# A change to a kernel

A Trainium2 kernel in raw Bass. Each change is traced through the code before it is run; then its result is given, and at the end why.

## The inputs

From the reference program:

~~~python
kernel_name = 'mk_xattn_ffn_d2_seqx_r8_2e4a65'
~~~

The reference program's inputs, by name, type and shape:

~~~text
x: float32 [16, 128, 128]
ctx_768: float32 [16, 128, 96]
L0_xattn_wq: float32 [128, 128]
L0_xattn_bq: float32 [128]
L0_xattn_wk: float32 [96, 128]
L0_xattn_bk: float32 [128]
L0_xattn_wv: float32 [96, 128]
L0_xattn_bv: float32 [128]
L0_xattn_wo: float32 [128, 128]
L0_xattn_bo: float32 [128]
L0_ffn_gate_w: float32 [8, 128]
L0_ffn_We: float32 [8, 128, 128]
L1_xattn_Wq: float32 [128, 1024]
L1_xattn_Wk: float32 [96, 1024]
L1_xattn_Wv: float32 [96, 1024]
L1_xattn_Wo: float32 [1024, 128]
L1_xattn_bo: float32 [128]
L1_xattn_q_down: float32 [128, 32]
L1_xattn_q_up: float32 [32, 1024]
L1_xattn_q_alpha: float32 [1]
L1_xattn_k_down: float32 [96, 32]
L1_xattn_k_up: float32 [32, 1024]
L1_xattn_k_alpha: float32 [1]
L1_xattn_v_down: float32 [96, 32]
L1_xattn_v_up: float32 [32, 1024]
L1_xattn_v_alpha: float32 [1]
L1_xattn_o_down: float32 [1024, 32]
L1_xattn_o_up: float32 [32, 128]
L1_xattn_o_alpha: float32 [1]
L1_xattn_Wk_ipa: float32 [96, 1024]
L1_xattn_Wv_ipa: float32 [96, 1024]
L1_ffn_router_w1: float32 [128, 128]
L1_ffn_router_w2: float32 [128, 16]
L1_ffn_w1: float32 [16, 128, 256]
L1_ffn_w2: float32 [16, 128, 256]
L1_ffn_w3: float32 [16, 256, 128]
~~~

## The kernel

This version passes the check below. Parts that the changes do not touch are left out, as marked.

~~~python
from contextlib import ExitStack
import concourse.bass as bass
from concourse import mybir
F32 = mybir.dt.float32
BF16 = mybir.dt.bfloat16
I32 = mybir.dt.int32
ALU = mybir.AluOpType
ACT = mybir.ActivationFunctionType
X = mybir.AxisListType.X
B, S, D = 16, 128, 128
C = 96
H = 16
D0 = D // H
D1 = 64
ID = H * D1
RANK = 32
IPA = 4
# ... lines 18 to 23 left out
CH = 4
NCH = H // CH
BANK = 512
def named(make, prefix, names):
    return type(prefix, (), {name: make(f"{prefix}_{name}") for name in names.split()})
def after(eng, sem, value):
    if not isinstance(value, int) or value >= 1:
        eng.wait_ge(sem, value)
def there(b):
    return not isinstance(b, int) or 0 <= b < B
def there_expert(e):
    return not isinstance(e, int) or e < E1
def pipelined(eng, body, before_last=None):
    for b in (-1, 0, 1):
        body(b, b % 2)
    with eng.Fori(0, (B - 4) // 4) as i:
        for k in range(4):
            body(i * 4 + (k + 2), k % 2)
    for b in (B - 2, B - 1, B):
        if b == B - 1 and before_last:
            before_last()
        body(b, b % 2)
def build_program(nc, T, out):
    with ExitStack() as ctx:
        def sb(name, shape, dt=F32):
# ... lines 49 to 60 stand in the diff
        ident_bf = sb("ident_bf", [128, 128], BF16)
        pick = sb("pick", [H, H, 128], BF16)
        minus_half = sb("minus_half", [128, B])
        x_all = sb("x_all", [128, B, D])
        ctx_all = sb("ctx_all", [128, B, C])
        stats = sb("stats", [128, B, 6])
        mv = sb("mv", [128, B, 2])
        veps = sb("veps", [128, B])
        rstd = sb("rstd", [128, B, 1])
# ... lines 70 to 89 left out
        early = Arena("early", 15872)
        late = Arena("late", 11776)
        wide = Arena("wide", 8192)
        ctx_in = sb("ctx_in", [128, 2, 128])
        xn = sb("xn", [128, 2, D])
        xT = sb("xT", [128, 2, 128])
        cT = sb("cT", [128, 2, 128])
        qT = sb("qT", [128, 2, 128])
        q_bf = sb("q_bf", [128, 2, 128], BF16)
# ... lines 99 to 111 stand in the diff
        pT = sb("pT", [128, 2, CH, 128])
        rsum = sb("rsum", [128, 2, H])
        o = wide.take([128, 2, ID])
        oT = wide.take([128, 2, 8, 128])
        attn1_slots = late.at
        wq0 = early.take([D, D])
        wk0 = early.take([C, D])
# ... lines 119 to 126 stand in the diff
        lower = sb("lower", [128, E0, E0])
        ys = early.take([128, 2, E0, D])
        ysum = sb("ysum", [128, 2, D])
        attn0_end, early.at = early.at, 0
        xn0 = early.take([128, B, D])
        xT0 = early.take([128, B, 128])
        lg = early.take([128, B, E0])
        beat = early.take([128, B, E0, E0])
        tie = early.take([128, B, E0, E0])
        nbeat = early.take([128, B, E0])
        top0 = early.take([128, B])
        ew = early.take([128, B, E0])
# ... lines 139 to 143 left out
        early.at = attn0_end
# ... lines 145 to 155 left out
        ipa_pT = sb("ipa_pT", [H * IPA + 1, 2, 128])
# ... lines 157 to 160 left out
        ext = late.take([C + RANK, 2, C])
# ... lines 162 to 187 left out
        xT4, hT4 = (kT[:, n, :, :].rearrange("p (n k) t -> p n k t", n=4) for n in range(2))
        oh = kT
# ... lines 190 to 193 left out
        ex_sum = sb("ex_sum", [128, 2, 1])
        top = sb("top", [128, 2, CAP])
        top_at = sb("top_at", [128, 2, CAP], mybir.dt.uint32)
        top_at_f = sb("top_at_f", [128, 2, CAP])
        slot_at = sb("slot_at", [128, B, EG])
# ... lines 199 to 210 stand in the diff
                            "smax maxed negT negT_sb score exp pv rsum o oTr0 oTr1 oT_sb proj x_new stats "
                            "ipa_score ipa_step ipa_sub ipa_exp ipa_p ipa_turn ipa_pT")
        R = named(sem, "r", "wide count xn tr xT hid h logit step ex turned slot")
        G = named(sem, "g", "xn row turned oh got xg")
        X1 = named(sem, "x", "w0 w1 w2 w3 gv silu h eo eo_act eo_dve")
        w_in = (X1.w0, X1.w1, X1.w2, X1.w3)
        Y = named(sem, "y", "sum x_new stored")
        turn_bank = [bank[n] for n in (0, 3, 4, 7)]
        def down_rows(n):
            return slice(0, RANK) if n == 0 else slice(C, C + RANK)
# ... lines 221 to 223 left out
        def engines_meet(eng, n):
            eng.drain().then_inc(phase_end, 1)
            eng.wait_ge(phase_end, 5 * n)
        def act_exp(act, Z, keys, width, b, j):
            act.wait_ge(Z.score, b * NCH + j + 1)
            after(act, Z.pv, b * NCH + j - 1)
            act.activation(pT[0:keys, j % 2, :, :], blocks(SCB[j % 2], keys), ACT.Exp,
                           scale=float(width) ** -0.5).then_inc(Z.exp, 1)
        def dve_max(dve, Z, f, j, column, keys):
            dve.wait_ge(Z.smax, f * NCH + j + 1)
            after(dve, Z.negT, f)
            dve.tensor_reduce(negmax[:, column:column + CH], blocks(MAXB)[:, :, 0:keys], X, ALU.max,
                              negate=True).then_inc(Z.maxed, 1)
        def dve_negmaxT(dve, Z, f, uf, to):
            dve.wait_ge(Z.negT, f + 1)
            dve.tensor_copy(negmaxT[0:H, uf, :], to[0:H, 0:128]).then_inc(Z.negT_sb, 1)
        def dve_xn(dve, Z, b, u):
            dve.tensor_scalar(xn[:, u, :], x_all[:, b, :], mv[:, b, 0:1], rstd[:, b, :],
                              ALU.subtract, ALU.mult).then_inc(Z.xn, 1)
        def dve_residual(dve, Z, t, add):
            dve.tensor_tensor(x_all[:, t, :], add, x_all[:, t, :], ALU.add).then_inc(Z.x_new, 1)
# ... lines 245 to 264 stand in the diff
        def experts(eng, first, body):
            first(0, 0, 0)
            with eng.Fori(0, EG - 1) as i:
                for q in range(4):
# ... lines 269 to 273 left out
        def eo_got(q, half, n):
            return bank[4 + 2 * (q % 2) + half][32 * n:32 * n + 32, 0:2 * D].rearrange("p (k d) -> p k d", k=2)
        def eo_rows(g, q, half, n):
            return eo_all[32 * q:32 * q + 32, :, :, :].rearrange("p (h k n) g d -> p h n g k d", h=2, k=2)[:, half, n, g, :, :]
        @block.sync
        def _(sp):
            def load(first, end, x_done, ctx_done):
# ... lines 281 to 296 stand in the diff
                sp.dma_start(w[0:rows, :], T["L1_xattn_" + name]).then_inc(got.attn1, 16)
            sp.dma_start(wo1[:, :, :], T["L1_xattn_Wo"].rearrange("(c p) n -> p c n", p=128)).then_inc(got.attn1, 16)
            sp.dma_start(ipa_v[H * IPA:H * IPA + 1, :, :], T["L1_xattn_bo"].rearrange("(a b n) -> a b n", a=1, b=1)
                         .broadcast_to((1, B, D))).then_inc(got.attn1, 16)
            for n, name in enumerate("qkvo"):
                sp.dma_start(alpha[:, n:n + 1], T[f"L1_xattn_{name}_alpha"].rearrange("(a n) -> a n", a=1)
                             .broadcast_to((128, 1))).then_inc(got.attn1, 16)
            for n, (name, rows) in enumerate((("q", D), ("k", C), ("v", C))):
                sp.dma_start(down[0:rows, n, :], T[f"L1_xattn_{name}_down"]).then_inc(got.attn1, 16)
                sp.dma_start((up_q[:, :], wk1[C:C + RANK, :], wv1[C:C + RANK, :])[n], T[f"L1_xattn_{name}_up"])\
                    .then_inc(got.attn1, 16)
            sp.dma_start(down_o[:, :, :], T["L1_xattn_o_down"].rearrange("(c p) r -> p c r", p=128)).then_inc(got.attn1, 16)
            sp.dma_start(up_o[:, :], T["L1_xattn_o_up"]).then_inc(got.attn1, 16)
            sp.dma_start(ctx_ipa[:, :], T["ctx_768"][:, ORG:S, :].rearrange("b j c -> b j c")).then_inc(got.attn1, 16)
            sp.dma_start(wki[:, :], T["L1_xattn_Wk_ipa"]).then_inc(got.attn1, 16)
            sp.dma_start(wvi[:, :], T["L1_xattn_Wv_ipa"]).then_inc(got.attn1, 16)
# ... lines 313 to 341 left out
        def _(pool):
            pool.memset(minus_half[:, :], -0.5).then_inc(made.consts, 1)
            pool.memset(ident[:, :], 0.0).then_inc(made.ident, 1)
            pool.memset(ident_bf[:, :], 0.0).then_inc(made.ident, 1)
            pool.wait_ge(made.ident, 2)
            for m in (ident, ident_bf):
                pool.affine_select(out=m[:, :], in_=m[:, :], compare_op=ALU.not_equal, fill=1.0, base=0,
                                   pattern=[[-1, 128]], channel_multiplier=1).then_inc(made.ident, 1)
            pool.memset(hmask[:, :], 1.0).then_inc(made.hmask, 1)
            for base, way in ((0, 1), (D0 - 1, -1)):
                pool.wait_ge(made.hmask, 1 if way == 1 else 2)
                pool.affine_select(out=hmask[:, :], in_=hmask[:, :], compare_op=ALU.is_ge, fill=0.0, base=base,
                                   pattern=[[-D0 * way, H]], channel_multiplier=way).then_inc(made.hmask, 1)
            pool.memset(negmax[:, :], 0.0).then_inc(made.consts, 1)
            pool.tensor_copy(ext[:, :, :], ident[:, 0:C].unsqueeze(1).broadcast_to((128, 2, C))).then_inc(made.ext, 1)
            def rstds(n, first, end):
                pool.wait_ge(ln.veps, 2 * n - 1 if first == 0 else 2 * n)
# ... lines 359 to 388 stand in the diff
            pool.memset(ipa_kT, 0.0).then_inc(W.zeros, 1)
            pool.memset(ipa_vT, 0.0).then_inc(W.zeros, 1)
            pool.memset(lower[:, :, :], 1.0).then_inc(F.lower, 1)
            pool.wait_ge(F.lower, 1)
# ... lines 393 to 395 left out
            pool.memset(mT[C:128, :, :], 0.0).then_inc(made.pad, 1)
            pool.wait_ge(made.pad, 2)
            pool.wait_ge(W.made, 19)
            pool.memset(v1[:, :, :, D1:D1 + 1], 1.0)
            rstds(3, 0, B - 2)
            rstds(3, B - 2, B)
            engines_meet(pool, 2)
            def body(b, u):
                f, uf = b + 1, 1 - u
                if isinstance(b, int) and b == -1:
                    pool_ctx(pool, Z, 0, 0)
                    pool_ctx(pool, Z, 1, 1)
                if there(b + 2) and not (isinstance(b, int) and b == -1):
                    pool_ctx(pool, Z, b + 2, u)
# ... lines 410 to 416 left out
            pool.tensor_copy(rw2_wide[:, :].rearrange("p (b n) -> p b n", b=8)[:, :, 0:E1],
                             rw2[:, :].unsqueeze(1).broadcast_to((D, 8, E1))).then_inc(R.wide, 1)
            rstds(4, 0, B - 2)
            rstds(4, B - 2, B)
            engines_meet(pool, 3)
            def body(b, u):
                pool.wait_ge(R.tr, 4)
                after(pool, G.got, b - 1)
                pool.tensor_copy(xn[:, u, :], xn_all[:, b, :]).then_inc(G.xn, 1)
            body(0, 0)
            body(1, 1)
            with pool.Fori(0, B // 2 - 1) as i:
                body(i * 2 + 2, 0)
                body(i * 2 + 3, 1)
            engines_meet(pool, 4)
# ... lines 432 to 439 stand in the diff
                    dve.bn_aggr(mv[:, b, :], stats[:, b, :]).then_inc(ln.mv, 1)
                dve.wait_ge(ln.mv, (n - 1) * B + end)
                dve.tensor_scalar(veps[:, first:end], mv[:, first:end, 1], EPS, None, ALU.add).then_inc(ln.veps, 1)
            def first_statistics(first, end, loaded):
                dve.wait_ge(loaded, 16)
# ... lines 445 to 505 stand in the diff
            dve.tensor_copy(gateT[:, :], TB[:, 0:E0]).then_inc(F.gateT, 1)
            dve.wait_ge(F.lower, 2)
            normalize(xn0, B - 2, B, 4, F.xn)
            steps = 0
            def step(ins):
                nonlocal steps
                steps += 1
                ins.then_inc(F.step, 1)
# ... lines 514 to 516 left out
            step(dve.tensor_copy(lg[:, :, :], PB[0][:, 0:B * E0].rearrange("p (b e) -> p b e", b=B)))
# ... lines 518 to 532 left out
            def body(b, u):
                t, half = b - 1, E0 // 2
# ... lines 535 to 562 left out
            def norm(b, u, j):
                dve.wait_ge(Z.pv, b * NCH + j + 1)
                got_o = OB[j % 2][:, 0:CH * (D1 + 1)].rearrange("p (h d) -> p h d", h=CH)
                sums = rsum[:, u, CH * j:CH * j + CH]
                dve.reciprocal(sums, got_o[:, :, D1]).then_inc(Z.rsum, 1)
                dve.wait_ge(Z.rsum, b * NCH + j + 1)
                dve.tensor_tensor(o[:, u, CH * D1 * j:CH * D1 * (j + 1)].rearrange("p (h d) -> p h d", h=CH),
                                  got_o[:, :, 0:D1], sums.unsqueeze(2).broadcast_to((128, CH, D1)), ALU.mult)\
                    .then_inc(Z.o, 1)
# ... lines 572 to 687 left out
            def body(b, u):
                after(dve, G.turned, b - 1)
                for g in range(EG):
                    ins = dve.tensor_scalar(oh_bf[:, u, g, :], count[:, :], slot_at[:, b, g:g + 1], None, ALU.is_equal)
                ins.then_inc(G.row, 1)
# ... lines 693 to 703 left out
            def body(e, g, q):
                if there_expert(e + 1):
                    gated(e + 1, g, q + 1)
                for k in range(EG):
                    dve.tensor_scalar(ohw[:, e, k, :], count[:, :], slot_at[:, e, k:k + 1],
                                      slot_w[:, e, k:k + 1], ALU.is_equal, ALU.mult)
                dve.wait_ge(X1.eo, e + 1)
                for n in range(4):
                    ins = dve.tensor_copy(eo_rows(g, q, 1, n), eo_got(q, 1, n))
                ins.then_inc(X1.eo_dve, 1)
# ... lines 714 to 716 left out
            with dve.Fori(0, B // 2) as i:
                for u in range(2):
                    b = i * 2 + u
                    dve.wait_ge(Y.sum, b + 1)
                    dve.tensor_tensor(x_all[:, b, :], bank[u][:, 0:D], x_all[:, b, :], ALU.add).then_inc(Y.x_new, 1)
        @block.scalar
# ... lines 723 to 756 stand in the diff
                act.activation(xT0[:, 4 * n:4 * n + 4, :], blocks(turn_bank[n]), ACT.Copy).then_inc(F.xT, 1)
            act.wait_ge(F.step, 3)
            act.activation(ew[:, :, :], ew[:, :, :], ACT.Exp).then_inc(F.ex, 1)
            act.wait_ge(got.attn1, 16 * 20)
            act.activation(alpha[:, :], alpha[:, :], ACT.Copy, scale=1.0 / RANK).then_inc(W.alpha, 1)
            act.wait_ge(W.alpha, 1)
            act.wait_ge(W.turned, 3)
            act.wait_ge(made.ext, 1)
            for n, to in enumerate((downT[:, 0, :], ext[C:C + RANK, 0, :], ext[C:C + RANK, 1, :])):
                rows = down_rows(n)
                act.activation(to, blocks(PB[1])[rows, n, 0:(D, C, C)[n]], ACT.Copy, scale=alpha[rows, n:n + 1])\
                    .then_inc(W.downT, 1)
            for n in range(2):
                act.activation(downT[:, 1 + 4 * n:5 + 4 * n, :], blocks(SCB[n], RANK), ACT.Copy,
                               scale=alpha[0:RANK, 3:4]).then_inc(W.downT, 1)
# ... lines 772 to 808 left out
            for b in range(B):
                act.wait_ge(F.y, b + 1)
                after(act, F.ysum, b - 1)
                for e in range(E0 // 2):
                    act.activation(ys[:, b % 2, e, :], blocks((SCB, OB)[b % 2][0])[:, e, :], ACT.Copy,
                                   scale=ffn_w[:, b, e:e + 1]).then_inc(F.ys0, 1)
# ... lines 815 to 866 left out
            def body(b, u):
                t = b - 1
                if there(b):
                    act.wait_ge(G.turned, b + 1)
                    after(act, G.got, b - 1)
                    act.activation(oh[:, u, 0:4, 0:128], blocks(bank[u]), ACT.Copy).then_inc(G.oh, 1)
                if there(t):
                    act.wait_ge(G.got, t + 1)
                    act.activation(xgT[:, t, :, :], bank[2 + (1 - u)][:, :].rearrange("p (e s) -> p e s", e=E1), ACT.Copy)\
                        .then_inc(G.xg, 1)
# ... lines 877 to 884 left out
            def silus(e, g, q):
                for c in range(2):
                    act.wait_ge(X1.gv, 2 * e + c + 1)
                    after(act, X1.h, 2 * e + c - 1)
                    act.activation(sg[:, c, :], bank[2 * c][:, :], ACT.Silu).then_inc(X1.silu, 1)
            def body(e, g, q):
                if there_expert(e + 1):
                    silus(e + 1, g, q + 1)
                act.wait_ge(X1.eo, e + 1)
                for n in range(4):
                    ins = act.activation(eo_rows(g, q, 0, n), eo_got(q, 0, n), ACT.Copy)
                ins.then_inc(X1.eo_act, 1)
            act.drain().then_inc(X1.eo_act, 2)
            experts(act, silus, body)
            engines_meet(act, 5)
        @block.tensor
# ... lines 901 to 990 stand in the diff
            def logits(n):
                pe.wait_ge(F.xT, n + 1)
                for b in range(4 * n, 4 * n + 4):
                    mm = pe.matmul(PB[0][:, E0 * b:E0 * b + E0], xT0[:, b, :], gateT[:, :], start=True, stop=True)
                mm.then_inc(F.logit, 1)
            for n in range(4):
                pe.wait_ge(F.xn, 4 * n + 4)
# ... lines 998 to 1000 left out
                for k in range(4):
                    mm = pe.transpose(blocks(turn_bank[n])[:, k, :], xn0[:, 4 * n + k, :], ident[:, :])
                mm.then_inc(F.tr, 1)
# ... lines 1004 to 1014 left out
            def fold(s):
# ... lines 1016 to 1018 left out
                if s < 2:
                    for c in range(4):
                        part = slice(128 * (4 * s + c), 128 * (4 * s + c) + 128)
                        pe.matmul(blocks(to)[:, c, :], wq1[:, part], ident[:, :], start=True, stop=False)
                        mm = pe.matmul(blocks(to)[:, c, :], up_q[:, part], downT[:, 0, :], start=False, stop=True)
                elif s < 4:
                    for c in range(4):
                        part = slice(128 * (4 * (s - 2) + c), 128 * (4 * (s - 2) + c) + 128)
# ... lines 1027 to 1078 left out
            def maxima(f, uf, j):
                if j == 0:
                    pe.wait_ge(Z.x_bf, f + 1)
                pe.wait_ge(Z.k_bf, 2 * f + 1 + j // 2)
                after(pe, Z.maxed, f * NCH + j)
                pe.matmul(blocks(MAXB)[:, :, 0:ORG], x_bf[:, uf, :], k_bf[:, uf, CH * j:CH * j + CH, 0:ORG],
                          start=True, stop=True).then_inc(Z.smax, 1)
            def scores(b, u, j):
                if j == 0:
                    for s in (Z.negT_sb, Z.k0_sb, Z.k1_sb, Z.k2_sb, Z.k3_sb):
                        pe.wait_ge(s, b + 1)
                after(pe, Z.exp, b * NCH + j - 1)
                for g in range(CH):
                    h = CH * j + g
                    to = blocks(SCB[j % 2], ORG)[:, g, :]
                    pe.matmul(to, pick[0:H, h, 0:ORG], negmaxT[0:H, u, :], start=True, stop=False)
                    mm = pe.matmul(to, kT[:, u, h, 0:ORG], xT[:, u, :], start=False, stop=True)
                mm.then_inc(Z.score, 1)
            def values(b, u, j):
                pe.wait_ge(Z.exp, b * NCH + j + 1)
                if j == 0:
                    pe.wait_ge(Z.v0_sb, b + 1)
                    pe.wait_ge(Z.v1_sb, b + 1)
                after(pe, Z.o, b * NCH + j - 1)
                for g in range(CH):
                    mm = pe.matmul(OB[j % 2][:, (D1 + 1) * g:(D1 + 1) * (g + 1)], pT[0:ORG, j % 2, g, :],
                                   v1[0:ORG, u, CH * j + g, :], start=True, stop=True)
                mm.then_inc(Z.pv, 1)
# ... lines 1107 to 1273 left out
~~~

## The check

Each version is built for the chip and then run in the instruction-level simulator with its race detector on. The run must end, and the outputs must be finite and agree with the reference within bounds. A version can fail by a data race, a semaphore race, a deadlock, NaN or inf, wrong values, a read of memory that it has not written, or a refusal by the build. The simulator fills memory that was never written with NaN and refuses most reads of bytes that still belong to an earlier tile. The race detector takes semaphore waits and drains, with what follows from them, as order. Queue order serves between TensorE's matmuls and transposes, except in the row-tile case below; on another engine it does not order a compute instruction's write after an earlier compute instruction's read, whatever the distance. It also counts as data races, when nothing orders them, two engines on one PSUM bank and 32-partition quadrant, reads included; two matmuls from different row tiles of one tiling mode into one bank and quadrant; and two Pool instructions in which different Q7 cores both read or both write the same 16 partitions, the cores being counted from each operand's start partition. A wait on an engine's compute instruction covers its earlier compute instructions. Most reads of SBUF or PSUM bytes last written under another tensor's name are refused, padding included.

## Change 1, to the kernel above

~~~diff
--- before.py
+++ after.py
@@ -49,12 +49,17 @@
             return ctx.enter_context(nc.sbuf_tensor(name, shape, dt))
         def sem(name):
             return ctx.enter_context(nc.semaphore(name))
-        bank = [ctx.enter_context(nc.psum_tensor(f"bank{n}", [128, BANK], F32)) for n in range(8)]
+        banks = ctx.enter_context(nc.psum_tensor("bank", [128, 8, BANK], F32))
+        bank = [banks[:, n, :] for n in range(8)]
+        TURN0, OUT0 = bank[0], bank[1]
+        MAX0, SC0 = banks[:, 2:4, :], banks[:, 4:8, :]
         MAXB = bank[0]
         SCB = bank[1:3]
         OB = bank[3:5]
         PB = bank[5:7]
         TB = bank[7]
+        def tile_rows(i):
+            return slice(32 * i, 32 * i + 32)
         def blocks(b_, rows=128):
             return b_[0:rows, :].rearrange("p (g n) -> p g n", g=CH)
         ident = sb("ident", [128, 128])
@@ -99,13 +104,26 @@
         kT = wide.take([128, 2, H, S])
         x_bf = sb("x_bf", [128, 2, 128], BF16)
         k_bf = late.take([128, 2, H, 128], BF16)
-        qm = early.take([128, 2, H, 128])
-        km_bf = early.take([128, 2, H, 128], BF16)
-        vm = early.take([128, 2, 2, 8, 136])
+        qm0 = early.take([128, 4, CH, 128])
+        p0T = early.take([128, 2, CH, CH, 128])
+        vm0 = early.take([128, 5, CH, 128])
+        km0 = early.take([128, 3, CH, 128], BF16)
+        early.take([128, 1024])
         attn0_slots = early.at
-        o0T = sb("o0T", [64 + 1, 2, 2, 128])
-        rsum0 = sb("rsum0", [64, 2, 2, 128])
+        cT0 = kT[0:C, 0, :, :]
+        k0T = sb("k0T", [128, 4, 128])
+        q0T = sb("q0T", [128, 2, 128])
+        q0_bf = sb("q0_bf", [128, 3, 128], BF16)
+        xn_in = sb("xn_in", [128, 3, D])
+        negmax0 = sb("negmax0", [128, 2, 128], BF16)
+        negmax0T = sb("negmax0T", [128, 2, 128], BF16)
+        rsum0 = sb("rsum0", [128, 2, 128])
+        o0T = sb("o0T", [128, 2, 128])
         hmask = sb("hmask", [128, H])
+        own_row = sb("own_row", [128, CH])
+        first_row = sb("first_row", [128, CH])
+        own_col = sb("own_col", [128, CH, 128])
+        pick0 = sb("pick0", [128, CH, 128], BF16)
         v1 = late.take([128, 2, H, D1 + 1])
         negmax = sb("negmax", [128, 128], BF16)
         negmaxT = sb("negmaxT", [128, 2, 128], BF16)
@@ -119,8 +137,10 @@
         bq0 = sb("bq0", [128, 1])
         bk0 = sb("bk0", [128, 1])
         wv0 = early.take([C, D])
-        bv0 = early.take([128, D])
-        wo0 = early.take([64 + 1, 2, D])
+        bv0 = sb("bv0", [128, 1])
+        bv0_wide = early.take([128, 128])
+        bias0 = early.take([128, D])
+        wo0 = early.take([128, D])
         gate_in = sb("gate_in", [E0, D])
         gateT = early.take([D, E0])
         we = early.take([D, E0, D])
@@ -199,12 +219,12 @@
         slot_w = sb("slot_w", [128, B, EG])
         ipa_v_dram = nc.dram_tensor("ipa_v_scratch", (B, 2 * IPA, 8, D), F32, kind="Internal").ap()
         block = ctx.enter_context(nc.Block())
-        made = named(sem, "made", "ext consts ident pick hmask vm0 vm1 ones pad")
+        made = named(sem, "made", "ext consts ident pick hmask masks cols bias_w bias_p bias ones pad")
         got = named(sem, "got", "x0 x ctx0 ctx attn0 ffn0 attn1 ipa route stored")
         ln = named(sem, "ln", "stats mv veps rstd")
         phase_end = sem("phase_end")
-        A = named(sem, "a", "ctx_in xn tr xc_T qk qm km km_pool v q_sb k_sb v_sb q_bf k_bf smax maxed negT negT_sb "
-                            "score exp pv rsum o oTr oT_sb proj x_new stats")
+        A = named(sem, "a", "ctx_tr cT xn xb tr xT qkv q_sb q_bf k_sb vm km qm smax maxed negT negT_sb "
+                            "score exp pv rsum o proj x_new stats")
         F = named(sem, "f", "gate_tr gateT lower xn tr xT logit step ex slot y ys0 ys1 ysum x_new stats")
         W = named(sem, "w", "turned downT alpha zeros made taken out back")
         Z = named(sem, "z", "ctx_in xn tr xc_T x_bf k0 k1 k2 k3 v0 v1 k0_sb k1_sb k2_sb k3_sb v0_sb v1_sb k_bf "
@@ -245,20 +265,10 @@
             dve.wait_ge(Z.x_new, t + 1)
         def dve_stats(dve, Z, t):
             dve.bn_stats(stats[:, t, :], x_all[:, t, :]).then_inc(Z.stats, 1)
-        def pe_transpose_in(pe, Z, to, f, uf, freed):
-            pe.wait_ge(Z.xn, f + 1)
-            pe.wait_ge(Z.ctx_in, f + 1)
-            after(pe, Z.v_sb, freed)
-            pe.transpose(to[:, 0:128], xn[:, uf, :], ident[:, :])
-            pe.transpose(to[:, 128:256], ctx_in[:, uf, :], ident[:, :]).then_inc(Z.tr, 1)
         def act_transposed_in(act, Z, of, f, uf):
             act.wait_ge(Z.tr, f + 1)
             act.activation(xT[:, uf, :], of[:, 0:128], ACT.Copy).then_inc(Z.xc_T, 1)
             act.activation(cT[:, uf, :], of[:, 128:256], ACT.Copy).then_inc(Z.xc_T, 1)
-        def empty_values(eng, u, made_vm):
-            eng.memset(vm[:, u, :, :, :], 0.0).then_inc(made_vm, 1)
-            eng.wait_ge(made_vm, 1)
-            eng.memset(vm[:, u, :, :, 64:64 + D0], 1.0).then_inc(made_vm, 1)
         def pool_ctx(pool, Z, b, u):
             after(pool, Z.tr, b - 1)
             pool.tensor_copy(ctx_in[:, u, 0:C], ctx_all[:, b, :]).then_inc(Z.ctx_in, 1)
@@ -281,16 +291,15 @@
                 sp.dma_start(x_all[:, first:end, :], T["x"][first:end, :, :].rearrange("b s d -> s b d")).then_inc(x_done, 16)
                 sp.dma_start(ctx_all[:, first:end, :], T["ctx_768"][first:end, :, :].rearrange("b s c -> s b c"))\
                     .then_inc(ctx_done, 16)
-            load(0, 2, got.x0, got.ctx0)
+            load(0, 4, got.x0, got.ctx0)
             sp.dma_start(wq0[:, :], T["L0_xattn_wq"]).then_inc(got.attn0, 16)
             sp.dma_start(wk0[:, :], T["L0_xattn_wk"]).then_inc(got.attn0, 16)
-            for bias, name in ((bq0, "L0_xattn_bq"), (bk0, "L0_xattn_bk")):
+            for bias, name in ((bq0, "L0_xattn_bq"), (bk0, "L0_xattn_bk"), (bv0, "L0_xattn_bv")):
                 sp.dma_start(bias[:, :], T[name].rearrange("(p a) -> p a", a=1)).then_inc(got.attn0, 16)
             sp.dma_start(wv0[:, :], T["L0_xattn_wv"]).then_inc(got.attn0, 16)
-            sp.dma_start(bv0[:, :], T["L0_xattn_bv"].rearrange("(a n) -> a n", a=1).broadcast_to((128, D))).then_inc(got.attn0, 16)
-            sp.dma_start(wo0[0:64, :, :], T["L0_xattn_wo"].rearrange("(a p) n -> p a n", a=2)).then_inc(got.attn0, 16)
-            sp.dma_start(wo0[64:65, 1, :], T["L0_xattn_bo"].rearrange("(a n) -> a n", a=1)).then_inc(got.attn0, 16)
-            load(2, B, got.x, got.ctx)
+            sp.dma_start(wo0[:, :], T["L0_xattn_wo"]).then_inc(got.attn0, 16)
+            sp.dma_start(bias0[:, :], T["L0_xattn_bo"].rearrange("(a n) -> a n", a=1).broadcast_to((128, D))).then_inc(got.attn0, 16)
+            load(4, B, got.x, got.ctx)
             sp.dma_start(gate_in[:, :], T["L0_ffn_gate_w"]).then_inc(got.ffn0, 16)
             sp.dma_start(we[:, :, :], T["L0_ffn_We"].rearrange("e d m -> d e m")).then_inc(got.ffn0, 16)
             for w, rows, name in ((wq1, D, "Wq"), (wk1, C, "Wk"), (wv1, C, "Wv")):
@@ -359,30 +368,39 @@
                 pool.tensor_tensor(rstd[:, first:end, 0], veps[:, first:end], minus_half[:, first:end], ALU.pow)\
                     .then_inc(ln.rstd, 1)
             pool.memset(ctx_in[:, :, C:128], 0.0).then_inc(made.pad, 1)
-            pool.wait_ge(got.ctx0, 16)
-            pool_ctx(pool, A, 0, 0)
-            pool_ctx(pool, A, 1, 1)
-            rstds(1, 0, 2)
+            for g in range(CH):
+                cols = own_col[:, g, :].rearrange("p (i c) -> p i c", i=4)
+                pool.memset(cols, 0.0).then_inc(made.cols, 1)
+                pool.wait_ge(made.cols, 2 * g + 1)
+                pool.memset(cols[:, :, D0 * g:D0 * g + D0], 1.0).then_inc(made.cols, 1)
+            rstds(1, 0, 4)
+            pool.memset(negmax0[:, :, :], 0.0).then_inc(made.consts, 1)
             pool.memset(pick[:, :, :], 0.0).then_inc(made.pick, 1)
             pool.wait_ge(made.pick, 1)
             pool.affine_select(out=pick[:, :, :], in_=pick[:, :, :], compare_op=ALU.not_equal, fill=1.0,
                                base=0, pattern=[[-1, H], [0, 128]], channel_multiplier=1).then_inc(made.pick, 1)
-            def body(b, u):
-                f, uf = b + 1, 1 - u
-                if isinstance(b, int) and b == 0:
-                    empty_values(pool, 1, made.vm1)
-                    rstds(1, 2, B)
-                    pool.wait_ge(got.ctx, 16)
-                if there(f):
-                    pool.wait_ge(A.k_sb, f + 1)
-                    after(pool, A.smax, (f - 1) * NCH)
-                    half = (128, H // 2, 128)
-                    pool.tensor_tensor(km_bf[:, uf, H // 2:H, :], kT[:, uf, 0, :].unsqueeze(1).broadcast_to(half),
-                                       hmask[:, H // 2:H].unsqueeze(2).broadcast_to(half), ALU.mult)\
-                        .then_inc(A.km_pool, 1)
-                if there(b + 2) and not (isinstance(b, int) and b == -1):
-                    pool_ctx(pool, A, b + 2, u)
-            pipelined(pool, body)
+            wide0 = (128, CH, 128)
+            own_rows = own_row[:, :].unsqueeze(2).broadcast_to(wide0)
+            pool.wait_ge(made.masks, 1)
+            pool.wait_ge(made.bias, 1)
+            def body(b):
+                a, c = b + 4, b + 3
+                if b == -3:
+                    rstds(1, 4, B)
+                if there(a):
+                    pool.wait_ge(A.xn, a + 1)
+                    pool.tensor_tensor(x_all[:, a, :], x_all[:, a, :], bias0[:, :], ALU.add).then_inc(A.xb, 1)
+                if there(c):
+                    pool.wait_ge(A.k_sb, c + 1)
+                    after(pool, A.smax, 2 * (c - 2))
+                    pool.tensor_tensor(km0[:, c % 3, :, :], k0T[:, c % 4, :].unsqueeze(1).broadcast_to(wide0), own_rows,
+                                       ALU.mult).then_inc(A.km, 1)
+                    pool.wait_ge(A.q_sb, c + 1)
+                    after(pool, A.score, 2 * (c - 3))
+                    pool.tensor_tensor(qm0[:, c % 4, :, :], q0T[:, c % 2, :].unsqueeze(1).broadcast_to(wide0), own_rows,
+                                       ALU.mult).then_inc(A.qm, 1)
+            for b in range(-4, B):
+                body(b)
             rstds(2, 0, B - 2)
             rstds(2, B - 2, B)
             engines_meet(pool, 1)
@@ -432,8 +450,7 @@
             engines_meet(pool, 5)
         @block.vector
         def _(dve):
-            for ones in (o0T[64:65, :, :, :], ipa_pT[H * IPA:H * IPA + 1, :, :]):
-                dve.memset(ones, 1.0).then_inc(made.ones, 1)
+            dve.memset(ipa_pT[H * IPA:H * IPA + 1, :, :], 1.0).then_inc(made.ones, 1)
             def variances(stats_done, n, first, end):
                 dve.wait_ge(stats_done, end)
                 for b in range(first, end):
@@ -445,61 +462,76 @@
                 for b in range(first, end):
                     dve_stats(dve, ln, b)
                 variances(ln.stats, 1, first, end)
-            first_statistics(0, 2, got.x0)
+            first_statistics(0, 4, got.x0)
+            dve.wait_ge(made.hmask, 3)
+            dve.tensor_reduce(own_row[:, :], hmask[:, :].rearrange("p (i g) -> p g i", g=CH), X, ALU.add)\
+                .then_inc(made.masks, 1)
+            dve.wait_ge(made.ident, 4)
+            dve.tensor_reduce(first_row[:, :], ident[:, :].rearrange("p (i r) -> p r i", i=4)[:, 0:CH, :], X, ALU.add)\
+                .then_inc(made.masks, 1)
+            dve.wait_ge(made.masks, 2)
+            dve.tensor_copy(pick0[:, :, :], first_row[:, :].unsqueeze(2).broadcast_to((128, CH, 128))).then_inc(made.masks, 1)
+            def xn0_of(b):
+                dve.tensor_scalar(xn_in[:, b % 3, :], x_all[:, b, :], mv[:, b, 0:1], rstd[:, b, :],
+                                  ALU.subtract, ALU.mult).then_inc(A.xn, 1)
             dve.wait_ge(ln.rstd, 1)
-            dve_xn(dve, A, 0, 0)
-            empty_values(dve, 0, made.vm0)
+            xn0_of(0)
             dve.wait_ge(got.attn0, 16 * 8)
-            dve.wait_ge(made.consts, 2)
-            dve.wait_ge(made.hmask, 3)
+            dve.tensor_copy(bv0_wide[:, :], bv0[:, :].broadcast_to((128, 128))).then_inc(made.bias_w, 1)
+            dve.wait_ge(made.bias_p, 1)
+            dve.tensor_tensor(bias0[:, :], OUT0[:, 0:D], bias0[:, :], ALU.add).then_inc(made.bias, 1)
+            dve.wait_ge(made.consts, 3)
+            dve.wait_ge(made.cols, 2 * CH)
             def normalize(to, first, end, rstds_done, done):
                 dve.wait_ge(ln.rstd, rstds_done)
                 for b in range(first, end):
                     dve.tensor_scalar(to[:, b, :], x_all[:, b, :], mv[:, b, 0:1], rstd[:, b, :],
                                       ALU.subtract, ALU.mult).then_inc(done, 1)
-            def norm(t, ut):
-                dve.wait_ge(A.pv, t * NCH + NCH)
-                dve.reciprocal(rsum0[:, ut, :, :], OB[ut][64:128, 0:256].rearrange("p (a n) -> p a n", a=2))\
-                    .then_inc(A.rsum, 1)
-                dve.wait_ge(A.rsum, t + 1)
-                dve.tensor_tensor(o0T[0:64, ut, :, :], OB[ut][0:64, 0:256].rearrange("p (a n) -> p a n", a=2),
-                                  rsum0[:, ut, :, :], ALU.mult).then_inc(A.o, 1)
-            def body(b, u):
-                f, t, uo = b + 1, b - 1, 1 - u
-                if isinstance(b, int) and b == 0:
-                    first_statistics(2, B, got.x)
+            def maxima(m, pair):
+                dve.wait_ge(A.smax, 2 * m + pair + 1)
+                after(dve, A.negT, m - 1)
+                to = negmax0[:, m % 2, :].rearrange("p (i r) -> p i r", i=4)[:, 2 * pair:2 * pair + 2, 0:CH]
+                dve.tensor_reduce(to, MAX0.rearrange("p i (g n) -> p i g n", g=CH), X, ALU.max, negate=True)\
+                    .then_inc(A.maxed, 1)
+            def body(b):
+                c, n, m, t, y = b + 3, b + 1, b + 2, b - 1, b - 2
+                if b == -3:
+                    first_statistics(4, B, got.x)
+                if there(y):
+                    dve.wait_ge(A.proj, y + 1)
+                if there(n):
+                    dve.wait_ge(A.negT, n + 1)
+                    dve.tensor_copy(negmax0T[:, n % 2, :], OUT0[:, 256:384]).then_inc(A.negT_sb, 1)
+                if there(y):
+                    dve.wait_ge(A.xb, y + 1)
+                    dve_residual(dve, A, y, OUT0[:, 384:512])
+                if there(m):
+                    maxima(m, 0)
+                if there(y):
+                    dve_stats(dve, A, y)
+                if there(c):
+                    dve.wait_ge(A.qkv, c + 1)
+                    dve.wait_ge(A.q_bf, c + 1)
+                    if there(b + 4):
+                        dve.wait_ge(A.xT, b + 5)
+                    dve.tensor_tensor(vm0[:, c % 5, :, :], TURN0[:, 384:512].unsqueeze(1).broadcast_to((128, CH, 128)),
+                                      own_col[:, :, :], ALU.mult).then_inc(A.vm, 1)
+                if b == -3:
+                    dve.wait_ge(ln.rstd, 2)
+                if there(b + 5):
+                    xn0_of(b + 5)
+                if there(m):
+                    maxima(m, 1)
                 if there(t):
-                    norm(t, uo)
-                if isinstance(b, int) and b == B:
-                    normalize(xn0, 0, B - 2, 3, F.xn)
-                if there(f):
-                    dve.wait_ge(A.q_sb, f + 1)
-                    dve.tensor_tensor(qm[:, uo, :, :], qT[:, uo, :].unsqueeze(1).broadcast_to((128, H, 128)),
-                                      hmask[:, :].unsqueeze(2).broadcast_to((128, H, 128)), ALU.mult)\
-                        .then_inc(A.qm, 1)
-                    if isinstance(f, int) and f < 2:
-                        dve.wait_ge((made.vm0, made.vm1)[f], 2)
-                    dve.wait_ge(A.v, f + 1)
-                    dve.tensor_tensor(vm[:, uo, :, :, 0:D0],
-                                      PB[1][:, 0:D].rearrange("p (a h d) -> p a h d", a=2, h=8),
-                                      bv0[:, :].rearrange("p (a h d) -> p a h d", a=2, h=8), ALU.add)\
-                        .then_inc(A.v_sb, 1)
-                if isinstance(b, int) and b == 0:
-                    dve.wait_ge(ln.rstd, 2)
-                if there(b + 2):
-                    dve_xn(dve, A, b + 2, u)
-                if there(t):
-                    dve.wait_ge(A.proj, t + 1)
-                    dve_residual(dve, A, t, TB[:, 0:D])
-                if there(f):
-                    dve_max(dve, A, f, 0, 0, S)
-                if there(t):
-                    dve_stats(dve, A, t)
-                if there(f):
-                    for j in range(1, NCH):
-                        dve_max(dve, A, f, j, CH * j, S)
-                    dve_negmaxT(dve, A, f, uo, TB)
-            pipelined(dve, body, lambda: variances(A.stats, 2, 0, B - 2))
+                    dve.wait_ge(A.pv, t + 1)
+                    dve.reciprocal(rsum0[:, t % 2, :], OUT0[:, 128:256]).then_inc(A.rsum, 1)
+                    dve.wait_ge(A.rsum, t + 1)
+                    dve.tensor_tensor(o0T[:, t % 2, :], OUT0[:, 0:128], rsum0[:, t % 2, :], ALU.mult).then_inc(A.o, 1)
+            for b in range(-4, B + 2):
+                if b == B:
+                    variances(A.stats, 2, 0, B - 2)
+                body(b)
+            normalize(xn0, 0, B - 2, 3, F.xn)
             variances(A.stats, 2, B - 2, B)
             engines_meet(dve, 1)
             dve.wait_ge(F.gate_tr, 1)
@@ -723,34 +755,30 @@
         def _(act):
             act.preload_act_table(ACT.Exp)
             act.wait_ge(got.attn0, 16 * 8)
-            act.wait_ge(made.hmask, 3)
-            def body(b, u):
-                f, uf = b + 1, 1 - u
-                if there(f):
-                    act_transposed_in(act, A, PB[1], f, uf)
-                if there(b):
-                    act_exp(act, A, S, D0, b, 0)
-                if there(f):
-                    act.wait_ge(A.qk, f + 1)
-                    act.activation(qT[:, uf, :], PB[0][:, 0:128], ACT.Identity, bias=bq0[:, :])\
-                        .then_inc(A.q_sb, 1)
-                    act.activation(q_bf[:, uf, :], PB[0][:, 0:128], ACT.Identity, bias=bq0[:, :])\
-                        .then_inc(A.q_bf, 1)
-                    act.activation(kT[:, uf, 0, :], PB[0][:, 128:256], ACT.Identity, bias=bk0[:, :])\
-                        .then_inc(A.k_sb, 1)
-                    act.wait_ge(A.k_sb, f + 1)
-                    for h in range(H // 2):
-                        if h == 4 and there(b):
-                            act_exp(act, A, S, D0, b, 1)
-                        ins = act.activation(km_bf[:, uf, h, :], kT[:, uf, 0, :], ACT.Copy, scale=hmask[:, h:h + 1])
-                        if h % CH == CH - 1:
-                            ins.then_inc(A.km, 1)
-                elif there(b):
-                    act_exp(act, A, S, D0, b, 1)
-                if there(b):
-                    act_exp(act, A, S, D0, b, 2)
-                    act_exp(act, A, S, D0, b, 3)
-            pipelined(act, body)
+            def body(b):
+                a, c, n = b + 4, b + 3, b + 4
+                if n < 4:
+                    act.wait_ge(A.ctx_tr, n + 1)
+                    act.activation(cT0[:, 4 * n:4 * n + 4, :], blocks(SC0[:, n, :], C), ACT.Copy).then_inc(A.cT, 1)
+                if there(c):
+                    act.wait_ge(A.qkv, c + 1)
+                if there(a):
+                    act.wait_ge(A.tr, a + 1)
+                    act.activation(xT[:, a % 2, :], TURN0[:, 0:128], ACT.Copy).then_inc(A.xT, 1)
+                if there(c):
+                    act.activation(k0T[:, c % 4, :], TURN0[:, 256:384], ACT.Identity, bias=bk0[:, :]).then_inc(A.k_sb, 1)
+                    after(act, A.qm, c - 1)
+                    act.activation(q0T[:, c % 2, :], TURN0[:, 128:256], ACT.Identity, bias=bq0[:, :]).then_inc(A.q_sb, 1)
+                    act.activation(q0_bf[:, c % 3, :], TURN0[:, 128:256], ACT.Identity, bias=bq0[:, :]).then_inc(A.q_bf, 1)
+                if there(b):
+                    after(act, A.pv, b - 1)
+                    for pair in range(2):
+                        act.wait_ge(A.score, 2 * b + pair + 1)
+                        act.activation(p0T[:, b % 2, 2 * pair:2 * pair + 2, :, :],
+                                       SC0[:, 2 * pair:2 * pair + 2, :].rearrange("p i (g n) -> p i g n", g=CH), ACT.Exp,
+                                       scale=float(D0) ** -0.5).then_inc(A.exp, 1)
+            for b in range(-4, B):
+                body(b)
             engines_meet(act, 1)
             for n in range(4):
                 act.wait_ge(F.tr, n + 1)
@@ -901,90 +929,82 @@
         def _(pe):
             pe.wait_ge(made.ident, 4)
             pe.wait_ge(made.pad, 1)
-            pe.wait_ge(made.ones, 2)
+            pe.wait_ge(made.ones, 1)
+            def turn_ctx(n):
+                pe.wait_ge(got.ctx0 if n == 0 else got.ctx, 16)
+                for k in range(4):
+                    mm = pe.transpose(blocks(SC0[:, n, :], C)[:, k, :], ctx_all[:, 4 * n + k, :], ident[:, :])
+                mm.then_inc(A.ctx_tr, 1)
+            def maxima(m, pair):
+                pe.wait_ge(A.km, m + 1)
+                pe.wait_ge(A.q_bf, m + 1)
+                after(pe, A.maxed, 2 * m + pair - (1 - pair))
+                for i in (2 * pair, 2 * pair + 1):
+                    mm = pe.matmul(MAX0[:, i % 2, :], q0_bf[tile_rows(i), m % 3, :], km0[tile_rows(i), m % 3, :, :],
+                                   start=True, stop=True)
+                mm.then_inc(A.smax, 1)
+            def scores(b):
+                pe.wait_ge(A.negT_sb, b + 1)
+                pe.wait_ge(A.qm, b + 1)
+                pe.wait_ge(A.cT, 4)
+                after(pe, A.exp, 2 * b)
+                for g in range(CH):
+                    for i in range(4):
+                        pe.matmul(SC0[:, i, 128 * g:128 * g + 128], pick0[tile_rows(i), g, :], negmax0T[tile_rows(i), b % 2, :],
+                                  start=(g == 0), stop=False)
+                for i in range(4):
+                    mm = pe.matmul(SC0[:, i, :], k0T[tile_rows(i), b % 4, :], qm0[tile_rows(i), b % 4, :, :],
+                                   start=False, stop=True)
+                    if i % 2 == 1:
+                        mm.then_inc(A.score, 1)
+            def values(t):
+                pe.wait_ge(A.exp, 2 * t + 2)
+                pe.wait_ge(A.vm, t + 1)
+                after(pe, A.negT_sb, min(t + 3, B))
+                after(pe, A.x_new, t)
+                for part, of in ((0, vm0[:, t % 5, :, :]), (128, own_col)):
+                    for g in range(CH):
+                        for i in range(4):
+                            mm = pe.matmul(OUT0[tile_rows(i), part:part + 128], of[:, g, tile_rows(i)],
+                                           p0T[:, t % 2, i, g, :], start=(g == 0), stop=(g == CH - 1))
+                mm.then_inc(A.pv, 1)
+            def body(b):
+                a, c, n, m, t, y = b + 4, b + 3, b + 1, b + 2, b - 1, b - 2
+                if b + 4 < 4:
+                    turn_ctx(b + 4)
+                after(pe, A.xT, min(a, B))
+                after(pe, A.vm, min(c, B))
+                if there(a):
+                    pe.wait_ge(A.xn, a + 1)
+                    pe.transpose(TURN0[:, 0:128], xn_in[:, a % 3, :], ident[:, :]).then_inc(A.tr, 1)
+                if there(c):
+                    pe.wait_ge(A.xT, c + 1)
+                    pe.wait_ge(A.cT, c // 4 + 1)
+                    pe.matmul(TURN0[:, 256:384], wk0[:, :], cT0[:, c, :], start=True, stop=True)
+                    pe.matmul(TURN0[:, 128:256], wq0[:, :], xT[:, c % 2, :], start=True, stop=True)
+                    pe.matmul(TURN0[:, 384:512], cT0[:, c, :], wv0[:, :], start=True, stop=True).then_inc(A.qkv, 1)
+                after(pe, A.o, min(y + 1, B))
+                if there(n):
+                    pe.wait_ge(A.maxed, 2 * n + 2)
+                    pe.matmul(OUT0[:, 256:384], negmax0[:, n % 2, :], ident_bf[:, :], start=True, stop=True)\
+                        .then_inc(A.negT, 1)
+                if there(y):
+                    pe.matmul(OUT0[:, 384:512], o0T[:, y % 2, :], wo0[:, :], start=True, stop=True).then_inc(A.proj, 1)
+                if there(m):
+                    maxima(m, 0)
+                if there(b):
+                    scores(b)
+                if there(m):
+                    maxima(m, 1)
+                if there(t):
+                    values(t)
             pe.wait_ge(got.attn0, 16 * 8)
-            def maxima(f, uf, j):
-                if j < 2:
-                    pe.wait_ge(A.km, 2 * f + j + 1)
-                else:
-                    pe.wait_ge(A.km_pool, f + 1)
-                after(pe, A.maxed, f * NCH + j)
-                pe.matmul(blocks(MAXB), q_bf[:, uf, :], km_bf[:, uf, CH * j:CH * j + CH, :],
-                          start=True, stop=True).then_inc(A.smax, 1)
-            def scores(b, u, j):
-                if isinstance(b, int) and b == 0:
-                    pe.wait_ge(made.pick, 2)
-                if j == 0:
-                    pe.wait_ge(A.negT_sb, b + 1)
-                    pe.wait_ge(A.qm, b + 1)
-                    pe.wait_ge(A.k_sb, b + 1)
-                after(pe, A.exp, b * NCH + j - 1)
-                for g in range(CH):
-                    h = CH * j + g
-                    to = blocks(SCB[j % 2])[:, g, :]
-                    pe.matmul(to, pick[0:H, h, :], negmaxT[0:H, u, :], start=True, stop=False)
-                    mm = pe.matmul(to, kT[:, u, 0, :], qm[:, u, h, :], start=False, stop=True)
-                mm.then_inc(A.score, 1)
-            def values(b, u, j):
-                pe.wait_ge(A.exp, b * NCH + j + 1)
-                if isinstance(b, int) and b == 0:
-                    pe.wait_ge(made.vm0, 2)
-                if j == 0:
-                    pe.wait_ge(A.v_sb, b + 1)
-                    after(pe, A.o, b - 1)
-                half = j // 2
-                for g in range(CH):
-                    h = CH * (j % 2) + g
-                    own = vm[:, u, half, :, :].rearrange("p h c -> p (h c)")[:, 128 * h:128 * h + 128]
-                    mm = pe.matmul(OB[u][:, half * 128:half * 128 + 128], own, pT[:, j % 2, g, :],
-                                   start=(h == 0), stop=(h == 7))
-                mm.then_inc(A.pv, 1)
-            def body(b, u):
-                f, t, uo = b + 1, b - 1, 1 - u
-                if there(f):
-                    pe_transpose_in(pe, A, PB[1], f, uo, f)
-                if there(b):
-                    scores(b, u, 0)
-                if there(f):
-                    pe.wait_ge(A.xc_T, 2 * f + 2)
-                    after(pe, A.km, 2 * f)
-                    pe.matmul(PB[0][:, 0:128], wq0[:, :], xT[:, uo, :], start=True, stop=True)
-                    pe.matmul(PB[0][:, 128:256], wk0[:, :], cT[0:C, uo, :], start=True, stop=True).then_inc(A.qk, 1)
-                    pe.matmul(PB[1][:, 0:D], cT[0:C, uo, :], wv0[:, :], start=True, stop=True).then_inc(A.v, 1)
-                if there(b):
-                    scores(b, u, 1)
-                if there(t):
-                    pe.wait_ge(A.o, t + 1)
-                    if there(f):
-                        after(pe, A.negT_sb, f)
-                    pe.matmul(TB[:, 0:D], o0T[0:64, uo, 0, :], wo0[0:64, 0, :], start=True, stop=False)
-                    pe.matmul(TB[:, 0:D], o0T[:, uo, 1, :], wo0[:, 1, :], start=False, stop=True).then_inc(A.proj, 1)
-                if there(b):
-                    values(b, u, 0)
-                if there(f):
-                    maxima(f, uo, 0)
-                if there(b):
-                    scores(b, u, 2)
-                if there(f):
-                    maxima(f, uo, 1)
-                if there(b):
-                    values(b, u, 1)
-                if there(f):
-                    maxima(f, uo, 2)
-                if there(b):
-                    scores(b, u, 3)
-                if there(f):
-                    maxima(f, uo, 3)
-                if there(b):
-                    values(b, u, 2)
-                if there(f):
-                    after(pe, A.x_new, f - 1)
-                    pe.wait_ge(A.maxed, f * NCH + NCH)
-                    pe.matmul(TB[0:H, 0:128], negmax[:, 0:H], ident_bf[:, :], start=True, stop=True)\
-                        .then_inc(A.negT, 1)
-                if there(b):
-                    values(b, u, 3)
-            pipelined(pe, body)
+            pe.wait_ge(made.bias_w, 1)
+            pe.matmul(OUT0[:, 0:D], bv0_wide[:, :], wo0[:, :], start=True, stop=True).then_inc(made.bias_p, 1)
+            pe.wait_ge(made.masks, 3)
+            pe.wait_ge(made.bias, 1)
+            for b in range(-4, B + 2):
+                body(b)
             engines_meet(pe, 1)
             pe.wait_ge(got.ffn0, 32)
             pe.transpose(TB[:, 0:E0], gate_in[:, :], ident[0:E0, 0:E0]).then_inc(F.gate_tr, 1)
~~~

### Trace

1. Hunks in order.
- PSUM becomes one tensor `banks` [128, 8, 512]. New views are TURN0 (bank 0), OUT0 (bank 1), MAX0 (2-3) and SC0 (4-7).
- Buffers: early slots qm0 x4, p0T x2, vm0 x5, km0 x3 and a pad of 1024. cT0 is a view of kT. New `sb` tensors are k0T, q0T, q0_bf, xn_in, negmax0/T, the masks and pick0; rsum0 and o0T change shape.
- Semaphores: new `made.*` names and a new A set. Two helpers are removed.
- Loads: the first load covers batches 0-3, and bias loads change.
- Pool, DVE, ACT and PE: layer-0 attention is rewritten as a Python loop b = -4..B+1.

2. Early arena. The slots are 2048 + 4096 + 2560 + 768 + 1024 = 10496 words. The old ones were 4096 + 2048 + 4352 = 10496. The weights wq0, wk0, wv0, bv0_wide, bias0 and wo0 are 6 x 128 = 768, and the old set was 4 x 128 + 256 = 768. Everything behind stays in place. Separate `sb` tensors add about 11.5 KB and drop 4 KB per partition. The total rests on lines left out.

3. Removed helpers. `pe_transpose_in` used `Z.v_sb`, which the attn1 set lacks (it has v0_sb and v1_sb), so attn1 could not have called it. `made.ones` now gets one increment and PE waits for 1. `made.pick` is not waited on in layer 0, where pick is no longer read; `engines_meet` 1 drains Pool before attn1. The dropped Pool wait on got.ctx is covered the same way, since PE waits for it in `turn_ctx(1)`.

4. Constants. own_row[p,g] is 1 where (p//8)%4 == g. first_row is 1 where p%32 == g. own_col is 1 where (col%32)//8 == g; its semaphore ends at 2*CH = 8, which DVE awaits. consts reaches 3 with negmax0, and DVE waits for 3. masks goes 1, 2, 3, all from DVE; PE waits for 3 and Pool for 1. attn0 DMAs are wq, wk, three biases, wv, wo, bo = 8, matching `16 * 8`.

5. Bias. bv0_wide -> bias_w -> matmul in OUT0 -> bias_p -> DVE adds into bias0 -> bias 1, which Pool and PE await. Softmax rows sum to one, so bv@wo + bo may be added to x. Pool adds it after `A.xn, a + 1`, so the norm has read x. DVE's residual waits `A.xb, y + 1`. Values hold.

6. Start-up. rstds(1,0,4) gives rstd 1 and DVE makes xn(0), then xn(1) at b=-4. At b=-3 DVE runs the statistics for 4..15 first, Pool then runs rstds(1,4,B), and DVE waits for rstd 2 before xn(2). DVE at -3 also waits qkv 1 and xT 2: PE body -3 has xn 2 and cT 1, and ACT body -3 waits qkv 1 then tr 2. No cycle.

7. TURN0: can ACT and DVE read bank 0 together? At body b ACT waits qkv c+1 before even xT(a). DVE waits `A.q_bf, c + 1` and `A.xT, b + 5`, which follow ACT's reads. PE's next writes wait xT and `A.vm, min(c, B)`. At b=B-4 there is no a and q_bf suffices. At b=-3, PE waits xT 1 before tr(1). Disjoint in time.

8. MAX0: pair 0 waits only maxed 2m-1, yet it overwrites what DVE reads as (m-1,1), whose count is 2m. Does that race? Just before in the body, `pe.wait_ge(A.maxed, 2 * n + 2)` with n=m-1 gives 2m. For m=0 there is no earlier reader. Pair 1 waits 2m+1. The same waits separate row tiles 0 and 2 in bank 2, and 1 and 3 in bank 3.

9. SC0: row tile i always writes bank 4+i, so no two row tiles share a bank. The first pick matmul has start=True and clears the bank's bits; the other three find clear bits and overwrite; the k0T matmul then accumulates onto all 512 columns. The PSUM page of the Trainium skill states that rule. turn_ctx writes the same banks earlier; `A.cT, 4` orders it. exp(b-1) is awaited by `A.exp, 2 * b`. Score counts 2b+1 and 2b+2 cover banks 4-5 and 6-7.

10. OUT0: PE writes negT(n) and proj(y), and DVE waits for proj before copying negT. values(t=b-1) waits negT_sb min(b+2,16) and x_new b-1, after both reads. The next body waits o >= b. When no values ran (b=-1, 0), negT(n) is held by maxed 2n+2, which DVE issues after its negT copy. At b=15: negT_sb 16, x_new 14 = y+1. At b=17: o 16. In values, each M=32 matmul has its own quadrant; start at g==0 for columns 128-255 clears bits of the finished first group only, not data.

11. Slot reuse.
- km0 %3 waits smax 2(c-2), the end of maxima(c-3). qm0 %4 waits score 2(c-3).
- k0T %4 and q0_bf %3: ACT's qkv wait covers PE's scores(b-1) and maxima(b).
- vm0 %5 reader values(b-2) lies in PE body b-1, covered by qkv c+1.
- xn_in %3 and xT %2 are covered by qkv. negmax0 waits negT m-1; negmax0T is covered by negT n+1.
- p0T waits pv b-1. rsum0 and o0T are covered through proj y+1, since PE waited on o.
- q0T waits qm c-1.

12. Tail. At b=B, stats is 14, meeting `variances(A.stats, 2, 0, B - 2)`. `normalize` writes xn0 over qm0 after proj 16, past scores(15); rstd 3 comes from Pool's rstds(2,0,B-2). The residual's wait on x_new, at the top of a context hunk, precedes stats.

13. Operands. Each DVE instruction has one PSUM input; Pool touches none. Row and column tiles start at 0/32/64/96, outputs are at most 512 fp32 in one bank, and dtypes pair bf16 with bf16 and fp32 with fp32. Some matmuls give a [128, 512] output with a [32, 4, 128] moving operand; counts agree, and the Trainium skill does not say the shapes must match in form.

14. Weighing. No unordered pair, missing writer or cycle was found. The riskiest new access is maxima pair 0 on MAX0, closed by `pe.wait_ge(A.maxed, 2 * n + 2)`. What remains is the unseen SBUF total and the operand form. The forecast is a pass.

Verdict before the run: it passes the check (chance of passing: 84 in 100).

### Result

The version passed the check. It also gave the right result on a Trainium2 chip.

## Why change 1 passed

A near version failed with a data race:

~~~text
PsumBankConflict: PSUM bank conflict (core 0): DVE READ(bank) and the earlier PE WRITE(bank) both use PSUM bank 1, partitions 0-31, and nothing orders them: the earlier instruction is PE instruction #135 and engine DVE is only synchronized with PE instructions through #134.
Prior Instruction I-3722 :  PE Matmult out=[dt.float32@bank_set+896:[[4096, 128], [1, 128]]] in=[dt.float32@early_set+11136:[[15872, 128], [1, 128]], dt.float32@o0T_set:[[256, 128], [1, 128]]] start_tensor_calc=True stop_tensor_calc=True tile_size=(128, 128) tile_position=(0, 0)  update:S[a_proj]++1
[cut]
~~~

From that version to this one:

~~~diff
--- before.py
+++ after.py
@@ -498,9 +498,10 @@
                 if b == -3:
                     first_statistics(4, B, got.x)
+                if there(y):
+                    dve.wait_ge(A.proj, y + 1)
                 if there(n):
                     dve.wait_ge(A.negT, n + 1)
                     dve.tensor_copy(negmax0T[:, n % 2, :], OUT0[:, 256:384]).then_inc(A.negT_sb, 1)
                 if there(y):
-                    dve.wait_ge(A.proj, y + 1)
                     dve.wait_ge(A.xb, y + 1)
                     dve_residual(dve, A, y, OUT0[:, 384:512])
~~~

The easiest place to break was OUT0, bank 1, which holds negT in columns 256-383 and proj in 384-511. In one body PE issues negT(n), then proj(y) into the same bank. `dve.wait_ge(A.negT, n + 1)` covers PE only through negT, so the following copy could read the bank while proj writes it.

This version puts `dve.wait_ge(A.proj, y + 1)` before `dve.tensor_copy(negmax0T[:, n % 2, :], OUT0[:, 256:384])`. The copy then starts after both PE writes.

The near version took that wait only after the copy. Its message names the PE write at `bank_set+896`, which is 512 + 384, with `update:S[a_proj]++1`: the proj matmul, PE #135. DVE was synchronized through #134, which is likely negT. The DVE read is named only as READ(bank) in bank 1; it is this copy, the only DVE instruction that the moved wait passes; the residual already waited for proj.

The deciding rule is in the check's text and the PSUM page: two engines must not access one bank and quadrant at once, even at disjoint columns. In the other direction, `after(pe, A.negT_sb, min(t + 3, B))` and `after(pe, A.x_new, t)` hold PE's values writes behind DVE's reads.

The trace in hindsight. Step 10 decided it with "DVE waits for proj before copying negT", although step 14 ranked MAX0 as the riskier access. Step 10's "clears bits of the finished first group only" holds here only because the first group's own start had already cleared the others: a start clears the whole bank's bits in the written quadrant, negT and proj columns included; those groups are finished too. Step 13's "Each DVE instruction has one PSUM input" is false: `xn0_of` and the mask reductions have none; the true count is at most one. Step 1 is false in two details: only DVE and PE loop to B+1, while Pool and ACT stop at B-1 (`for b in range(-4, B)`), and bias0 is a new tensor, not one that changes shape. Step 2's total rested on left-out lines. The result settles the doubts about SBUF space and about the [128, 512] output with the [32, 4, 128] operand.

To carry over. When a rewrite packs several matmul results into one PSUM bank, check before each read by another engine that its wait covers the last TensorE write already free to run in that bank and quadrant, not only the write that produced the columns read.
